# Reordering the start-up of the Mamba section across ScalarE, VectorE and TensorE, and sharing the first scan-input products between two engines

A Trainium2 kernel in raw Bass, reviewed for correctness before it was run.

## The reference

~~~python
import numpy as np
import jax
import jax.numpy as jnp
def _softmax(x, axis=-1):
    return jax.nn.softmax(x, axis=axis)
def _gelu(x):
    return jax.nn.gelu(x, approximate=True)
def _silu(x):
    return jax.nn.silu(x)
def _sigmoid(x):
    return jax.nn.sigmoid(x)
def _layernorm(x, axis=-1, eps=1e-05):
    m = jnp.mean(x, axis=axis, keepdims=True)
    v = jnp.var(x, axis=axis, keepdims=True)
    return (x - m) / jnp.sqrt(v + eps)
def _scatter_add(tgt, idx, src, axis=0):
    return tgt.at[idx].add(src)
def _segment_sum(src, seg, n):
    return jax.ops.segment_sum(src, seg, n)
kernel_name = 'mk_hybrid_d1_jaxref_r4_97693e'
def setup_inputs(seed: int=0):
    np.random.seed(seed)
    _w = jnp.asarray
    def _L0_attn_a_setup():
        import jax, jax.numpy as jnp
        import numpy as np
        NUM_HEADS = 16
        D_MODEL = 256
        HEAD_DIM = D_MODEL // NUM_HEADS
        EPS = 1e-06
        def _feature_map(x):
            return jax.nn.elu(x) + 1.0
        key = jax.random.key(seed)
        ks = jax.random.split(key, 9)
        B, S, D = (4, 2048, D_MODEL)
        scale = 1.0 / np.sqrt(D)
        inputs_q = jax.random.normal(ks[0], (B, S, D), dtype=jnp.float32)
        Wq = jax.random.normal(ks[1], (D, D), dtype=jnp.float32) * scale
        Wk = jax.random.normal(ks[2], (D, D), dtype=jnp.float32) * scale
        Wv = jax.random.normal(ks[3], (D, D), dtype=jnp.float32) * scale
        Wo = jax.random.normal(ks[4], (D, D), dtype=jnp.float32) * scale
        bq = jnp.zeros((D,), jnp.float32)
        bk = jnp.zeros((D,), jnp.float32)
        bv = jnp.zeros((D,), jnp.float32)
        bo = jnp.zeros((D,), jnp.float32)
        return {'inputs_q': inputs_q, 'Wq': Wq, 'bq': bq, 'Wk': Wk, 'bk': bk, 'Wv': Wv, 'bv': bv, 'Wo': Wo, 'bo': bo}
    _L0_attn_a_in = _L0_attn_a_setup()
    def _L0_attn_b_setup():
        import jax, jax.numpy as jnp
        import numpy as np
        D_MODEL, D_STATE, D_CONV, EXPAND = (256, 16, 4, 2)
        D_INNER = EXPAND * D_MODEL
        BATCH, SEQ = (2, 512)
        def _forward(x, in_proj_w, conv_w, conv_b, dt_w, dt_b, A_log, D, B_w, C_w, out_w):
            xz = x @ in_proj_w.T
            xc, z = jnp.split(xz, 2, axis=-1)
            h = jnp.transpose(xc, (0, 2, 1))
            h = jnp.pad(h, ((0, 0), (0, 0), (D_CONV - 1, 0)))
            h = jax.lax.conv_general_dilated(h, conv_w, (1,), 'VALID', dimension_numbers=('NCH', 'OIH', 'NCH'))
            h = h + conv_b[None, :, None]
            u = jnp.transpose(h, (0, 2, 1))
            dt = jnp.clip(jax.nn.sigmoid(u @ dt_w.T + dt_b), 0.0001, 1.0)
            A = -jnp.exp(A_log)
            Bm = u @ B_w.T
            Cm = u @ C_w.T
            u_t = jnp.transpose(u, (1, 0, 2))
            dt_t = jnp.transpose(dt, (1, 0, 2))
            B_t = jnp.transpose(Bm, (1, 0, 2))
            C_t = jnp.transpose(Cm, (1, 0, 2))
            def step(state, inp):
                ut, dtt, bt, ct = inp
                dA = jnp.exp(jnp.clip(dtt[:, :, None] * A, -5.0, 5.0))
                dB = dtt[:, :, None] * bt[:, None, :] * ut[:, :, None]
                state = dA * state + dB + 1e-06
                y = jnp.sum(state * ct[:, None, :], axis=-1) + D * ut
                return (state, y)
            state0 = jnp.zeros((x.shape[0], D_INNER, D_STATE), x.dtype)
            _, ys = jax.lax.scan(step, state0, (u_t, dt_t, B_t, C_t))
            y = jnp.transpose(ys, (1, 0, 2))
            y = y * jax.nn.silu(z)
            return y @ out_w.T
        key = jax.random.key(seed)
        ks = jax.random.split(key, 10)
        inv = lambda n: 1.0 / np.sqrt(n)
        return {'x': jax.random.normal(ks[0], (BATCH, SEQ, D_MODEL), jnp.float32), 'in_proj_w': jax.random.uniform(ks[1], (2 * D_INNER, D_MODEL), jnp.float32, -inv(D_MODEL), inv(D_MODEL)), 'conv_w': jax.random.uniform(ks[2], (D_INNER, D_INNER, D_CONV), jnp.float32, -inv(D_INNER * D_CONV), inv(D_INNER * D_CONV)), 'conv_b': jax.random.uniform(ks[3], (D_INNER,), jnp.float32, -inv(D_INNER * D_CONV), inv(D_INNER * D_CONV)), 'dt_w': jax.random.uniform(ks[4], (D_INNER, D_INNER), jnp.float32, -inv(D_INNER), inv(D_INNER)), 'dt_b': jax.random.uniform(ks[5], (D_INNER,), jnp.float32, -inv(D_INNER), inv(D_INNER)), 'A_log': jax.random.normal(ks[6], (D_INNER, D_STATE), jnp.float32) * 0.01, 'D': jnp.ones((D_INNER,), jnp.float32), 'B_w': jax.random.uniform(ks[7], (D_STATE, D_INNER), jnp.float32, -inv(D_INNER), inv(D_INNER)), 'C_w': jax.random.uniform(ks[8], (D_STATE, D_INNER), jnp.float32, -inv(D_INNER), inv(D_INNER)), 'out_w': jax.random.uniform(ks[9], (D_MODEL, D_INNER), jnp.float32, -inv(D_INNER), inv(D_INNER))}
    _L0_attn_b_in = _L0_attn_b_setup()
    def _L0_ffn_setup():
        import jax, jax.numpy as jnp
        import numpy as np
        B, S, D, H, E = (4, 512, 256, 512, 8)
        key = jax.random.key(seed)
        ks = jax.random.split(key, 8)
        scale = 0.02
        return {'x': jax.random.normal(ks[0], (B, S, D), dtype=jnp.float32), 'Wr': jax.random.normal(ks[1], (D, E), dtype=jnp.float32) * scale, 'br': jnp.zeros((E,), dtype=jnp.float32), 'W1': jax.random.normal(ks[2], (E, D, H), dtype=jnp.float32) * scale, 'b1': jnp.zeros((E, H), dtype=jnp.float32), 'W2': jax.random.normal(ks[3], (E, H, D), dtype=jnp.float32) * scale, 'b2': jnp.zeros((E, D), dtype=jnp.float32)}
    _L0_ffn_in = _L0_ffn_setup()
    _d = {'L0_attn_a_inputs_q': _L0_attn_a_in['inputs_q'], 'L0_attn_a_Wq': _L0_attn_a_in['Wq'], 'L0_attn_a_bq': _L0_attn_a_in['bq'], 'L0_attn_a_Wk': _L0_attn_a_in['Wk'], 'L0_attn_a_bk': _L0_attn_a_in['bk'], 'L0_attn_a_Wv': _L0_attn_a_in['Wv'], 'L0_attn_a_bv': _L0_attn_a_in['bv'], 'L0_attn_a_Wo': _L0_attn_a_in['Wo'], 'L0_attn_a_bo': _L0_attn_a_in['bo'], 'L0_attn_b_in_proj_w': _L0_attn_b_in['in_proj_w'], 'L0_attn_b_conv_w': _L0_attn_b_in['conv_w'], 'L0_attn_b_conv_b': _L0_attn_b_in['conv_b'], 'L0_attn_b_dt_w': _L0_attn_b_in['dt_w'], 'L0_attn_b_dt_b': _L0_attn_b_in['dt_b'], 'L0_attn_b_A_log': _L0_attn_b_in['A_log'], 'L0_attn_b_D': _L0_attn_b_in['D'], 'L0_attn_b_B_w': _L0_attn_b_in['B_w'], 'L0_attn_b_C_w': _L0_attn_b_in['C_w'], 'L0_attn_b_out_w': _L0_attn_b_in['out_w'], 'L0_ffn_Wr': _L0_ffn_in['Wr'], 'L0_ffn_br': _L0_ffn_in['br'], 'L0_ffn_W1': _L0_ffn_in['W1'], 'L0_ffn_b1': _L0_ffn_in['b1'], 'L0_ffn_W2': _L0_ffn_in['W2'], 'L0_ffn_b2': _L0_ffn_in['b2']}
    _x0 = _d['L0_attn_a_inputs_q']
    _d['L0_attn_a_inputs_q'] = jax.random.normal(jax.random.fold_in(jax.random.key(seed), 1), (8, 512, 256), dtype=_x0.dtype)
    del _x0
    return _d
def reference(L0_attn_a_inputs_q, L0_attn_a_Wq, L0_attn_a_bq, L0_attn_a_Wk, L0_attn_a_bk, L0_attn_a_Wv, L0_attn_a_bv, L0_attn_a_Wo, L0_attn_a_bo, L0_attn_b_in_proj_w, L0_attn_b_conv_w, L0_attn_b_conv_b, L0_attn_b_dt_w, L0_attn_b_dt_b, L0_attn_b_A_log, L0_attn_b_D, L0_attn_b_B_w, L0_attn_b_C_w, L0_attn_b_out_w, L0_ffn_Wr, L0_ffn_br, L0_ffn_W1, L0_ffn_b1, L0_ffn_W2, L0_ffn_b2):
    def _L0_attn_a_ref(inputs_q, Wq, bq, Wk, bk, Wv, bv, Wo, bo):
        import jax, jax.numpy as jnp
        import numpy as np
        NUM_HEADS = 16
        D_MODEL = 256
        HEAD_DIM = D_MODEL // NUM_HEADS
        EPS = 1e-06
        def _feature_map(x):
            return jax.nn.elu(x) + 1.0
        B, S, D = inputs_q.shape
        H, Dh = (NUM_HEADS, HEAD_DIM)
        q = (inputs_q @ Wq + bq).reshape(B, S, H, Dh)
        k = (inputs_q @ Wk + bk).reshape(B, S, H, Dh)
        v = (inputs_q @ Wv + bv).reshape(B, S, H, Dh)
        q = _feature_map(q)
        k = _feature_map(k)
        kv = jnp.einsum('bkhd,bkhm->bhdm', k, v)
        out = jnp.einsum('bqhd,bhdm->bqhm', q, kv)
        normalizer = jnp.einsum('bqhd,bkhd->bqh', q, k)
        normalizer = jnp.maximum(normalizer, EPS)
        out = out / normalizer[..., None]
        out = out.reshape(B, S, D)
        return out @ Wo + bo
    def _L0_attn_b_ref(x, in_proj_w, conv_w, conv_b, dt_w, dt_b, A_log, D, B_w, C_w, out_w):
        import jax, jax.numpy as jnp
        import numpy as np
        D_MODEL, D_STATE, D_CONV, EXPAND = (256, 16, 4, 2)
        D_INNER = EXPAND * D_MODEL
        BATCH, SEQ = (2, 512)
        def _forward(x, in_proj_w, conv_w, conv_b, dt_w, dt_b, A_log, D, B_w, C_w, out_w):
            xz = x @ in_proj_w.T
            xc, z = jnp.split(xz, 2, axis=-1)
            h = jnp.transpose(xc, (0, 2, 1))
            h = jnp.pad(h, ((0, 0), (0, 0), (D_CONV - 1, 0)))
            h = jax.lax.conv_general_dilated(h, conv_w, (1,), 'VALID', dimension_numbers=('NCH', 'OIH', 'NCH'))
            h = h + conv_b[None, :, None]
            u = jnp.transpose(h, (0, 2, 1))
            dt = jnp.clip(jax.nn.sigmoid(u @ dt_w.T + dt_b), 0.0001, 1.0)
            A = -jnp.exp(A_log)
            Bm = u @ B_w.T
            Cm = u @ C_w.T
            u_t = jnp.transpose(u, (1, 0, 2))
            dt_t = jnp.transpose(dt, (1, 0, 2))
            B_t = jnp.transpose(Bm, (1, 0, 2))
            C_t = jnp.transpose(Cm, (1, 0, 2))
            def step(state, inp):
                ut, dtt, bt, ct = inp
                dA = jnp.exp(jnp.clip(dtt[:, :, None] * A, -5.0, 5.0))
                dB = dtt[:, :, None] * bt[:, None, :] * ut[:, :, None]
                state = dA * state + dB + 1e-06
                y = jnp.sum(state * ct[:, None, :], axis=-1) + D * ut
                return (state, y)
            state0 = jnp.zeros((x.shape[0], D_INNER, D_STATE), x.dtype)
            _, ys = jax.lax.scan(step, state0, (u_t, dt_t, B_t, C_t))
            y = jnp.transpose(ys, (1, 0, 2))
            y = y * jax.nn.silu(z)
            return y @ out_w.T
        return _forward(x, in_proj_w, conv_w, conv_b, dt_w, dt_b, A_log, D, B_w, C_w, out_w)
    def _L0_ffn_ref(x, Wr, br, W1, b1, W2, b2):
        import jax, jax.numpy as jnp
        import numpy as np
        B, S, D, H, E = (4, 512, 256, 512, 8)
        d = x.shape[-1]
        tokens = x.reshape(-1, d)
        logits = tokens @ Wr + br
        probs = jax.nn.softmax(logits, axis=-1)
        expert = jnp.argmax(probs, axis=-1)
        max_prob = jnp.take_along_axis(probs, expert[:, None], axis=-1)
        h = jax.nn.relu(jnp.einsum('td,edh->teh', tokens, W1) + b1[None])
        y = jnp.einsum('teh,ehd->ted', h, W2) + b2[None]
        out = jnp.take_along_axis(y, expert[:, None, None], axis=1)[:, 0, :]
        return (out * max_prob).reshape(x.shape)
    x = L0_attn_a_inputs_q
    x = x + _L0_attn_a_ref(_layernorm(x, axis=-1), L0_attn_a_Wq, L0_attn_a_bq, L0_attn_a_Wk, L0_attn_a_bk, L0_attn_a_Wv, L0_attn_a_bv, L0_attn_a_Wo, L0_attn_a_bo)
    x = x + _L0_ffn_ref(_layernorm(x, axis=-1), L0_ffn_Wr, L0_ffn_br, L0_ffn_W1, L0_ffn_b1, L0_ffn_W2, L0_ffn_b2)
    x = x + _L0_attn_b_ref(_layernorm(x, axis=-1), L0_attn_b_in_proj_w, L0_attn_b_conv_w, L0_attn_b_conv_b, L0_attn_b_dt_w, L0_attn_b_dt_b, L0_attn_b_A_log, L0_attn_b_D, L0_attn_b_B_w, L0_attn_b_C_w, L0_attn_b_out_w)
    x = x + _L0_ffn_ref(_layernorm(x, axis=-1), L0_ffn_Wr, L0_ffn_br, L0_ffn_W1, L0_ffn_b1, L0_ffn_W2, L0_ffn_b2)
    return x
_drawn_inputs = setup_inputs
def setup_inputs(seed=0):
    import zlib
    import numpy as np
    out = dict(_drawn_inputs(seed))
    spreads = {'L0_attn_a_bq': (0.0, 0.8),
     'L0_attn_a_bk': (0.0, 0.8),
     'L0_attn_a_bv': (0.0, 0.1),
     'L0_attn_a_bo': (0.0, 0.1),
     'L0_attn_b_D': (1.0, 0.6),
     'L0_ffn_br': (0.0, 0.1),
     'L0_ffn_b1': (0.0, 0.641),
     'L0_ffn_b2': (0.0, 0.1)}
    factors = {'L0_attn_a_Wq': 6.376,
     'L0_attn_a_Wk': 3.379,
     'L0_attn_b_conv_b': 8.0,
     'L0_attn_b_dt_w': 8.0,
     'L0_attn_b_dt_b': 8.0,
     'L0_attn_b_A_log': 8.0,
     'L0_attn_b_B_w': 8.0,
     'L0_attn_b_C_w': 7.845}
    for name, (base, spread) in spreads.items():
        noise = np.random.default_rng([zlib.crc32(name.encode()), seed]).standard_normal(out[name].shape)
        drawn = base * np.exp(spread * noise) if base else spread * noise
        out[name] = jnp.asarray(drawn.astype(out[name].dtype))
    for name, factor in factors.items():
        out[name] = (out[name] * factor).astype(out[name].dtype)
    return out
~~~

## The kernel before

This version passed the check below.

Parts that the change does not touch are left out, as marked.

~~~python
from contextlib import ExitStack
import concourse.bass as bass
from concourse import mybir
P = 128
BATCH, SEQ, D = 8, 512, 256
TOK = BATCH * SEQ
NCH = TOK // P
CPB = SEQ // P
KD = D // P
HEAD = 16
HPT = P // HEAD
E, HID = 8, 512
KH = HID // P
DI, NS, TAPS = 512, 16, 4
KI = DI // P
TILES = NCH + E - 1
TURNS = TILES // 2
XB = 8
XT = XB // 2
PAD = TAPS - 1
HALF = SEQ // 2
TURN_OF = ((0, 0), (0, 1), (1, 1), (1, 0))
PARTS, BOTH_END = 3 * len(TURN_OF), len(TURN_OF) - 1
LN_EPS, NORM_EPS = 1e-5, 1e-6
# ... lines 25 to 28 left out
ALU = mybir.AluOpType
ACT = mybir.ActivationFunctionType
AX = mybir.AxisListType
ds = bass.DynSlice
RC, RA, AHEAD = 2, 5, 3
XN = 2
SLOTS = NS * KI
LINKS = NS // 2 - 1
CONV_AT = ((0, 1, 2, 2, 3, 4, 5, 6), (7, 8, 8, 10, 11, 12, 13, 14), (14, 15, 16, 17, 18, 20, 21, 21), (22, 23, 24, 26, 28, 29, 30, 30))
UT_AT = (12, 19, 25, 34)
OUT_AT = ((23, 25, 25, 26, 28, 29, 32, 33), (38, 39, 41, 43, 43, 47, 49, 49))
BC_AT = (19, 23, 27, 34)
DT_AT = ((33, 34, 36, 36), (37, 38, 39, 40), (43, 44, 45, 47), (48, 49, 50, 51))
DTT_AT = (40, 44, 50, 55)
BT_AT = 41
SPIN_AT = (59, 61, 62)
C_STORE = 10
Z_AT = ((52, 53), (54, 55), (56, 57), (58, 59))
XT_AT = (52, 53, 55, 57)
UC_AT = (10, 18, 25, 32)
UTC_AT = (12, 21, 31, 36)
BCC_AT = 35
TH_AT = (37, 41, 47, 52)
ZTH_AT = (54, 56, 58, 60)
NORM_AFTER = (9, 10, 11, 12)
XTC_AT = (61, 63)
ADD_AT = ((7, 8, 10, 15), (12, 14, 14, 17))
FINAL_AT = (13, 15, 17, 21)
UPDATE_AT = (34, 50)
STAT_AT = (36, 38, 58, 63)
SKIP_AT = (3, 5, 8, 16)
CLIP_AT = (38, 42, 48, 52)
WT_AT = (40, 45, 51, 56)
BTC_AT = 44
GATE_AT = (55, 57, 59, 61)
XT_BANK, CONV_BANK, UT_BANK, OUT_BANK = (0, 7), (0, 1, 0, 1), (0, 1, 0, 1), (4, 5)
BC_BANK, BT_BANK, DT_BANK, DTT_BANK, Z_BANK, Y_BANK = 7, 7, (0, 1, 0, 1), (0, 1, 0, 1), (4, 5, 4, 5), (4, 5, 7, 4)
SCAN_BANK = (2, 3, 6)
DT_FIRST = (2, 3, 4, 5)
TAP_BANK = (7, 1, 0, 1, 0, 1, 0, 1)
AT_BANKS = ((6, 0, 3), (7, 3, 3), (1, 6, 2))
RING, WR = 4, 4
EARLY = 8
FEED_ORDER = (tuple(range(BATCH)), (4, 5, 0, 1, 2, 3, 6, 7))
FEED_PAIR = ([((0, 4), (5, 2), (1, 3))[i % 3] for i in range(BATCH)], [(0, 1)] * BATCH)
FEED_AT = (2, 10, 18, 26, 34, 42, 53)
BACK_AT = (1, 2, 5, 6)
IN_LAST = len(FEED_AT)
Z_END, ZTH_END, GATE_END = ((48, 48), (49, 49), (55, 55), (57, 57)), (50, 51, 57, 59), (51, 52, 58, 60)
SUM_AT = (58, 60, 60, 62), (61, 62, 63, 63)
Z_LAST, Y_LAST, OUT_LAST = (7, 4, 7, 4), (5, 0, 1, 7), (2, 3, 6, 4)
def h_buffers():
    free, use = [0.0] * 7, []
    for b in range(BATCH):
        for n in range(NS):
            start = SLOTS * b + KI * n
            i = min(range(7), key=lambda j: (free[j] > start, free[j]))
            free[i] = start + 14.0 if n >= 2 else SLOTS * (b + 1) + (16.0, 18.0)[n]
            use.append(i)
    return use
H = h_buffers()
H_LAST = [max((j for j in range(i) if H[j] == H[i]), default=None) for i in range(BATCH * NS)]
CEIL = 1.5 * 2 ** 30
V_TOK, V_PMAX, NV = 0, 1, 2
ROW = D + 2
RUN = NCH + 1
COLS = 40
GROUP = 8
C_ID, C_TRI, C_ONE, C_BLK = 0, P, 2 * P, 3 * P
C_RST = 4 * P
C_DESC = C_RST + E * RUN
C_IOTA = C_DESC + E
C_TOK = C_IOTA + COLS
C_LANE = C_TOK + NCH
C_ALL = C_LANE + P
def build(nc, T):
    with ExitStack() as ctx:
        sems = {}
        def S(name):
            if name not in sems:
                sems[name] = ctx.enter_context(nc.semaphore(name))
            return sems[name]
        def sb(name, shape, dt=F32):
            return ctx.enter_context(nc.sbuf_tensor(name, shape, dt))
# ... lines 113 to 132 left out
        far_flag = sb("far_flag", [P, 1], I32)
        m_bt = [sb(f"m_bt{i}", [P, CPB, NS]) for i in range(2)]
        wr = sb("wr", [P, KD, E])
        br = sb("br", [P, E])
        b1t = sb("b1t", [P, E, KH])
        tile_e = sb("tile_e", [P, COLS], I32)
        AR = 34850
# ... lines 140 to 152 left out
        FEED = fs.at
# ... lines 154 to 206 left out
        m_xt = [s.take(KD * (SEQ + PAD)).rearrange("p (k t) -> p k t", k=KD) for _ in range(2)]
        m_wt = [s.take(CPB * DI).rearrange("p (c d) -> p c d", c=CPB) for _ in range(2)]
        m_dbt = [s.take(CPB * DI).rearrange("p (c d) -> p c d", c=CPB) for _ in range(2)]
        m_a = [s.take(SEQ) for _ in range(RA)]
        m_h = [s.take(KI * SEQ).rearrange("p (k t) -> p k t", k=KI) for _ in range(5)]
# ... lines 212 to 218 left out
        m_bc = s.take(SEQ)
        m_xn = m_bc.rearrange("p (c d) -> p c d", c=XN)
        halves = [[w.rearrange("p c d -> p (c d)")[:, i * KD * SEQ:(i + 1) * KD * SEQ].rearrange("p (k t) -> p k t", k=KD)
                   for i in range(2)] for w in (m_wt[0], m_dbt[0])]
        staged = [w[:, i * CPB * D:(i + 1) * CPB * D].rearrange("p (c d) -> p c d", c=CPB)
                  for w in (m_dt[0].rearrange("p k t -> p (k t)"), u_raw[0]) for i in range(2)]
# ... lines 225 to 227 left out
        ps = [ctx.enter_context(nc.psum_tensor(f"ps{i}", [P, 512], F32)) for i in range(8)]
        xs = [nc.dram_tensor(f"rows{r}", (TOK + 1, ROW), F32, kind="Internal").ap() for r in range(2)]
        c_rows = [nc.dram_tensor(f"c_rows{i}", (NS, SEQ), F32, kind="Internal").ap() for i in range(2)]
        x_mid = nc.dram_tensor("residual", (TOK, D), F32, kind="Internal").ap()
# ... lines 232 to 251 left out
        LD_FFN = 16 * (E + 1)
        @block.sync
        def _(sp):
# ... lines 255 to 311 left out
            for b in range(BATCH):
                sp.wait_ge(S("m_cst"), 16 * (b + 1))
                for n in range(NS):
# ... lines 315 to 336 left out
                    if b == BATCH - 1 and n in BACK_AT:
                        k = BACK_AT.index(n)
                        sp.wait_ge(S("f1_rows"), 16 * RING)
                        sp.wait_ge(S("m_exp"), SLOTS * (BATCH - 1))
                        if k >= 2:
                            sp.wait_ge(S("m_y0"), KI * (BATCH - 1))
# ... lines 343 to 352 left out
        def _(g):
# ... lines 354 to 397 left out
            for s in range(2):
                g.tensor_tensor(xd_first[:, s], m_xt[0][:, :, PAD + 1 - 2 * s:PAD + SEQ - 2 * s:2],
                                m_xt[0][:, :, PAD:PAD + SEQ - 1:2], ALU.subtract).then_inc(S("m_xd"), 1)
            def m_norm(n, c):
                if c == 0:
                    g.wait_ge(S("m_cst"), 16 * n)
                    g.wait_ge(S("m_btr"), n)
                    if n >= RING:
                        g.wait_ge(S("ld_again"), 16 * (n - RING + 1))
                if c >= XN:
                    g.wait_ge(S("m_xct"), CPB * n + c - XN + 1)
                i = CPB * n + c
                g.tensor_scalar(m_xn[:, c % XN, :], x[:, kept(n) + c, :], rstd[:, i:i + 1], nw[2][:, i:i + 1],
                                ALU.mult, ALU.add).then_inc(S("m_xn"), 1)
            def c_product(i):
# ... lines 413 to 423 left out
            for i in range(BATCH * NS - 1):
                c_product(i)
                if i % NS in NORM_AFTER and i // NS < BATCH - 2:
                    for c in range(CPB):
                        if i % NS == NORM_AFTER[c]:
                            m_norm(i // NS + 2, c)
                if i % NS >= 2 and i < BATCH * NS - 4:
                    add_on(i)
# ... lines 432 to 436 left out
        def _(a):
# ... lines 438 to 516 left out
            def feed(r):
# ... lines 518 to 543 left out
                H = TILES // 2
# ... lines 545 to 559 left out
            for n in range(4, KD * TAPS):
                tap_copy(n)
            def m_norm(n, c):
                if c == 0:
                    a.wait_ge(S("m_stat0"), min(n, 1) + 1)
# ... lines 565 to 567 left out
                    if n >= RING:
                        a.wait_ge(S("ld_again"), 16 * (n - RING + 1))
                if c >= XN:
                    a.wait_ge(S("m_xct"), CPB * n + c - XN + 1)
                i = CPB * n + c
                a.activation(m_xn[:, c % XN, :], x[:, kept(n) + c, :], ACT.Identity, bias=nw[2][:, i:i + 1],
                             scale=rstd[:, i:i + 1]).then_inc(S("m_xn"), 1)
            def m_xtcopy(n, k):
# ... lines 576 to 594 left out
            def m_utevac(n, o):
                a.wait_ge(S("m_utr"), KI * n + o + 1)
                a.activation(m_wt[n % 2][:, :, o * P:(o + 1) * P],
                             ps[UT_BANK[o]][:, :].rearrange("p (c d) -> p c d", c=CPB), ACT.Copy)\
                    .then_inc(S("m_utc"), 1)
            def m_thevac(n, o):
                dt = dt_bank(n, o)[:, :]
                a.wait_ge(S("m_dmm"), KI * n + o + 1)
                a.activation(dt, dt, ACT.Tanh, bias=mvec[:, 1, o:o + 1], scale=0.5).then_inc(S("m_th"), 1)
            def m_zevac(b, o):
                a.wait_ge(S("m_zmm"), KI * b + o + 1)
                if b:
                    a.wait_ge(S("m_omm"), 2 * b)
                a.activation(m_sz[:, o, :], z_bank(b, o)[:, :], ACT.Tanh, scale=0.5).then_inc(S("m_zth"), 1)
            def m_skip(b, k):
                if k < 2:
                    a.wait_ge(S("m_sz"), KI * (b + 1))
                if k == 2:
                    a.wait_ge(S("m_xtc"), KD * min(b + 3, BATCH))
                    if b == 0:
                        a.wait_ge(S("m_btc"), 2)
                if k == 3:
                    a.wait_ge(S("m_y"), KI * b + 1)
                a.activation(ps[Y_BANK[k]][:, :], m_u[b % 2][:, k, :], ACT.Copy, scale=mvec[:, 2, k:k + 1])\
                    .then_inc(S("m_y0"), 1)
            def m_decay(g):
                b, n, k = g // SLOTS, g % SLOTS // KI, g % KI
                if n == 0:
                    a.wait_ge(S("m_dt1"), KI * b + k + 1)
                if g >= RA:
                    a.wait_ge(S("m_scan"), g - RA + 1)
                a.activation(m_a[g % RA], m_dt[b % 2][:, k, :], ACT.Exp, scale=a_neg[:, k, n:n + 1])\
                    .then_inc(S("m_exp"), 1)
            def m_input(i, c):
                b, n = i // NS, i % NS
                if n == 0 and c == 0:
                    a.wait_ge(S("m_wt"), KI * (b + 1))
                    a.wait_ge(S("m_btc"), b + 1)
                if i >= 2:
                    a.wait_ge(S("m_tr"), KI * (i - 1))
                a.activation(m_dbt[i % 2][:, c, :], m_wt[b % 2][:, c, :], ACT.Copy, bias=1e-6,
                             scale=m_bt[b % 2][:, c, n:n + 1]).then_inc(S("m_dbt"), 1)
            def m_pre(n, q):
                if q in UC_AT:
                    m_uevac(n, UC_AT.index(q))
                if q in UTC_AT:
                    m_utevac(n, UTC_AT.index(q))
                if q == BCC_AT:
                    m_bchi(n)
                if q in TH_AT:
                    m_thevac(n, TH_AT.index(q))
                if n < BATCH - 1 and q in XTC_AT:
                    m_xtcopy(n + 1, XTC_AT.index(q))
            a.wait_ge(S("m_zero"), 2)
            a.wait_ge(S("m_stat0"), 1)
            a.wait_ge(S("m_aexp"), 3)
            for c in range(CPB):
                m_norm(0, c)
            for k in range(KD):
                m_xtcopy(0, k)
            for o in range(KI):
                if o:
                    m_utevac(0, o - 1)
                m_both(o)
            m_utevac(0, KI - 1)
            m_bchi(0)
            for o in range(KI):
                m_thevac(0, o)
                if o == 2:
                    for k in range(KD):
                        m_decay(k)
            for g in range(KD, AHEAD):
                m_decay(g)
            for c in range(XN):
                m_norm(1, c)
            for c in range(CPB):
                m_input(0, c)
            for c in range(XN, CPB):
                m_norm(1, c)
            for k in range(KD):
                m_xtcopy(1, k)
            for b in range(BATCH):
                for q in range(SLOTS):
                    g = SLOTS * b + q
                    if g + AHEAD < SLOTS * BATCH:
                        m_decay(g + AHEAD)
                    if g + KI < SLOTS * BATCH:
                        m_input(g // KI + 1, q % KI)
                    if b and q in SKIP_AT:
                        m_skip(b - 1, SKIP_AT.index(q))
                    if b < BATCH - 1:
                        m_pre(b + 1, q)
                    else:
                        for i in range(IN_LAST):
                            for k in range(KD):
                                if q == FEED_AT[i] + 1 + k:
                                    x_copy(1, i, k)
                            if q == FEED_AT[i] + 6:
                                raw_copy(1, i)
                    zth_at = ZTH_END if b == BATCH - 1 else ZTH_AT
                    if q in zth_at:
                        m_zevac(b, zth_at.index(q))
            for i in range(IN_LAST, BATCH):
                for k in range(KD):
                    x_copy(1, i, k)
                raw_copy(1, i)
            feed(1)
        @block.vector
        def _(v):
            chain = S("v_chain")
            count = [0]
            def link(ins):
                count[0] += 1
                ins.then_inc(chain, 1)
                v.wait_ge(chain, count[0])
            def row_stats(c):
                return v.bn_stats(out=stats[:, row(c), :].rearrange("p a s -> p (a s)"),
                                  in_=x[:, row(c), :].rearrange("p a d -> p (a d)"))
            def layer_norm_scales(lo=0, hi=NCH, done=0):
                me, m2e, mo, m2o = [stats[:, lo:hi, i] for i in (1, 2, 4, 5)]
                d, q, var, t = [w[:, lo:hi] for w in nw]
                v.tensor_tensor(d, me, mo, ALU.subtract)
                v.tensor_tensor(q, me, mo, ALU.add)
                link(v.tensor_tensor(t, m2e, m2o, ALU.add))
                v.tensor_scalar(mean[:, lo:hi], q, 0.5, None, ALU.mult)
                link(v.tensor_scalar(var, t, 1.0 / D, LN_EPS, ALU.mult, ALU.add))
                link(v.tensor_tensor(q, d, d, ALU.mult))
                link(v.scalar_tensor_tensor(out=d, in0=q, scalar=0.25, in1=var, op0=ALU.mult, op1=ALU.add))
                y = rstd[:, lo:hi]
                link(v.tensor_scalar(y.bitcast(I32), d.bitcast(I32), -0.5, 1597463007.0, ALU.mult, ALU.add))
                for i in range(3):
                    link(v.tensor_tensor(q, y, y, ALU.mult))
                    link(v.scalar_tensor_tensor(out=t, in0=q, scalar=-0.5, in1=d, op0=ALU.mult, op1=ALU.mult))
                    last = v.scalar_tensor_tensor(out=y, in0=t, scalar=1.5, in1=y, op0=ALU.add, op1=ALU.mult)
                    if i == 2 and done:
                        last.then_inc(S("f_scales"), 1)
                        v.wait_ge(S("f_scales"), done)
                    else:
                        link(last)
            def ln_apply(out, c):
# ... lines 735 to 951 left out
            def m_join(o):
# ... lines 953 to 955 left out
                v.tensor_tensor(u, ps[CONV_BANK[o]][:, :].rearrange("p (s t) -> p t s", s=2),
                                u[:, :, 1].unsqueeze(2).to_broadcast([P, HALF, 2]), ALU.add).then_inc(S("m_u"), 1)
            def m_clip(n, o):
                v.wait_ge(S("m_th"), KI * n + o + 1)
                v.tensor_scalar(m_dt[n % 2][:, o, :], dt_bank(n, o)[:, :], 1.0, 2e-4, ALU.add, ALU.max).then_inc(S("m_dt1"), 1)
            def m_btcopy(n):
                v.wait_ge(S("m_btr"), n + 1)
                v.tensor_copy(m_bt[n % 2][:, :, :], ps[BT_BANK][:, :].rearrange("p (c j) -> p c j", c=CPB)[:, :, 0:NS])\
                    .then_inc(S("m_btc"), 1)
            def m_weigh(n, o):
                w = m_wt[n % 2][:, :, o * P:(o + 1) * P]
                v.wait_ge(S("m_dtr"), KI * n + o + 1)
                v.wait_ge(S("m_utc"), KI * n + o + 1)
                dt = (ps[DTT_BANK[o]] if n else dt_bank(n, o))[:, :].rearrange("p (c d) -> p c d", c=CPB)
                v.scalar_tensor_tensor(out=w, in0=dt, scalar=0.5, in1=w, op0=ALU.mult, op1=ALU.mult).then_inc(S("m_wt"), 1)
            def m_gate(b, o):
                v.wait_ge(S("m_zth"), KI * b + o + 1)
# ... lines 973 to 997 left out
            def m_stat(b, c):
                v.wait_ge(S("m_xupd"), 2 * b + c // 2 + 1)
                v.bn_stats(out=stats[:, place(b) + c, :], in_=x[:, kept(b) + c, :]).then_inc(S("m_stat"), 1)
            def m_pre(n, q):
                if q in CLIP_AT:
                    m_clip(n, CLIP_AT.index(q))
                if q == BTC_AT:
                    m_btcopy(n)
                if q in WT_AT:
                    m_weigh(n, WT_AT.index(q))
            def m_scan(g, clip):
                b, n, k = g // SLOTS, g % SLOTS // KI, g % KI
                if clip:
                    v.wait_ge(S("m_exp"), g + 1)
                    v.tensor_scalar(m_a[g % RA], m_a[g % RA], 0.006737946999085467, 148.4131591025766,
                                    ALU.max, ALU.min).then_inc(S("m_clip"), 1)
                    v.wait_ge(S("m_clip"), g + 1)
                v.wait_ge(S("m_tr"), g + 1)
                v.wait_ge(S("m_exp"), g + 1)
# ... lines 1017 to 1022 left out
            def m_last_product(k):
                v.wait_ge(S("m_scan"), SLOTS * BATCH)
                v.wait_ge(S("m_c_end"), 16)
                h = m_h[H[NS * BATCH - 1]][:, k, :]
# ... lines 1027 to 1029 left out
                h = m_h[H[NS * BATCH - 1]][:, k, :]
                return v.tensor_tensor(h, h, m_h[H[NS * BATCH - 3]][:, k, :], ALU.add)
            def m_last_skip(k):
                v.wait_ge(S("m_ysum"), k + 1)
                v.scalar_tensor_tensor(out=ps[Y_LAST[k]][:, :], in0=m_u[(BATCH - 1) % 2][:, k, :], scalar=mvec[:, 2, k:k + 1],
                                       in1=ps[Y_LAST[k]][:, :], op0=ALU.mult, op1=ALU.add).then_inc(S("m_y0"), 1)
            def m_last_add(k):
                v.wait_ge(S("m_y0"), KI * (BATCH - 1) + k + 1)
                v.tensor_tensor(ps[Y_LAST[k]][:, :], ps[Y_LAST[k]][:, :], m_h[H[NS * BATCH - 1]][:, k, :], ALU.add)\
                    .then_inc(S("m_add1"), 1)
            def m_last_final(k):
                v.wait_ge(S("m_add1"), KI * (BATCH - 1) + k + 1)
                v.wait_ge(S("m_sz"), KI * (BATCH - 1) + k + 1)
                v.scalar_tensor_tensor(out=m_sz[:, k, :], in0=ps[Y_LAST[k]][:, :], scalar=0.5, in1=m_sz[:, k, :],
                                       op0=ALU.mult, op1=ALU.mult).then_inc(S("m_y"), 1)
            def m_last_update(c):
                done = 2 * (BATCH - 1) + c + 1
                v.wait_ge(S("m_omm"), done)
                xv = x[:, kept(BATCH - 1) + c, :]
                v.tensor_tensor(xv, ps[OUT_LAST[c]][:, 0:D], xv, ALU.add).then_inc(S("m_xupd"), 1)
            def m_last_stat(c):
                v.wait_ge(S("m_xupd"), 2 * (BATCH - 1) + c + 1)
                v.bn_stats(out=stats[:, place(BATCH - 1) + c, :], in_=x[:, kept(BATCH - 1) + c, :]).then_inc(S("m_stat"), 1)
            def m_close(b, q):
                for k in range(KI):
                    if q == ADD_AT[0][k]:
                        m_add_even(b, k)
                for k in range(KI):
                    if q == ADD_AT[1][k]:
                        m_add_odd(b, k)
                for k in range(KI):
                    if q == FINAL_AT[k]:
                        m_final(b, k)
            def m_all(clip):
                for b in range(BATCH):
                    for q in range(SLOTS):
                        m_scan(SLOTS * b + q, clip)
                        if b:
                            m_close(b - 1, q)
                        if b < BATCH - 1:
                            m_pre(b + 1, q)
                        if b and q in UPDATE_AT:
                            m_update(b - 1, UPDATE_AT.index(q), OUT_BANK[UPDATE_AT.index(q)])
                        if b and q in STAT_AT:
                            m_stat(b - 1, STAT_AT.index(q))
                        gate_at = GATE_END if b == BATCH - 1 else GATE_AT
                        if q in gate_at:
                            m_gate(b, gate_at.index(q))
            v.wait_ge(S("ld_mid1"), 16 * (BATCH - 1))
            for c in range(CPB, NCH // 2):
                row_stats(c)
            m_join(0)
            for c in range(NCH // 2, NCH - 1):
                row_stats(c)
            link(row_stats(NCH - 1))
            m_join(1)
            layer_norm_scales(CPB, NCH)
            shifts(CPB, NCH)
            m_join(2)
            m_join(3)
            for q in range(SLOTS):
                m_pre(0, q)
            binds = v.value_load(far_flag[0:1, 0:1], min_val=0, max_val=P * KI * NS)
            with v.If(binds > 0):
                m_all(True)
            with v.Else():
                m_all(False)
            for k in range(KI):
                last = m_last_product(k)
            link(last)
            for k in range(KI):
                last = m_last_pair(k)
            link(last)
            for k in range(KI + 1):
                if k < KI:
                    m_last_skip(k)
                if k:
                    m_last_final(k - 1)
                if k < KI:
                    m_last_add(k)
            for c in range(CPB + 1):
                if c < CPB:
                    m_last_update(c)
                if c:
                    m_last_stat(c - 1)
            feed(1, "m_stat", NCH)
        @block.tensor
        def _(t):
            def turned(bank, src, k, n):
                return t.transpose(bank, src[:, k * P:(k + 1) * P], ident)
            def a_turn(b):
                t.wait_ge(S("a_xn"), b + 1)
                if not (isinstance(b, int) and b == 0):
                    t.wait_ge(S("a_xt"), b)
                for k in range(KD):
                    for c in range(CPB):
                        last = turned(ps[k][:, c * P:(c + 1) * P], a_xn[:, c, :], k, c)
                last.then_inc(S("a_tr"), 1)
            def a_query(b):
                t.wait_ge(S("a_xt"), b + 1)
                for m in range(KD):
                    for k in range(KD):
                        last = t.matmul(ps[2 + m][:, :], wqkv[:, k, m * P:(m + 1) * P], a_xt[:, k, :],
                                        start=(k == 0), stop=(k == KD - 1))
                last.then_inc(S("a_q"), 1)
            def a_keyvalue(b):
                for c in range(CPB):
                    if c >= 2:
                        t.wait_ge(S("a_kb"), CPB * b + c - 1)
                    for k in range(KD):
                        last = t.matmul(ps[4 + c % 2][:, :], a_xt[:, k, c * P:(c + 1) * P], wqkv[:, k, D:3 * D],
                                        start=(k == 0), stop=(k == KD - 1))
                    last.then_inc(S("a_kvp"), 1)
            def a_attend(b):
                t.wait_ge(S("a_qf"), b + 1)
                t.wait_ge(S("a_mask"), b + 1)
                if not (isinstance(b, int) and b == 0):
                    t.wait_ge(S("a_xadd"), b)
                for bank, u0, n in AT_BANKS:
                    for u in range(u0, u0 + n):
                        c, k = u // KD, u % KD
                        at = (u - u0) * (P + HPT)
# ... lines 1152 to 1195 left out
            def x_turn(r, i):
# ... lines 1197 to 1201 left out
                else:
# ... lines 1203 to 1206 left out
                    if i == 0:
                        t.wait_ge(S("m_wt"), KI * BATCH)
                    elif i < IN_LAST:
                        t.wait_ge(S("f_raw"), BATCH + i)
                    else:
                        t.wait_ge(S("m_scan"), SLOTS * BATCH)
                for c in range(CPB):
                    if r and b == BATCH - 1 and c:
# ... lines 1215 to 1264 left out
            def feed(r):
# ... lines 1266 to 1318 left out
                H = TILES // 2
# ... lines 1320 to 1338 left out
            t.wait_ge(S("tapw"), TAPS * KD)
            def m_turn(n, c):
                t.wait_ge(S("m_xn"), CPB * n + c + 1)
                if n == 1 and c == 0:
                    t.wait_ge(S("m_utc"), KI)
                if n and c == 0:
                    t.wait_ge(S("m_btc"), n)
                if n >= 2 and c == 0:
                    t.wait_ge(S("m_wt"), KI * (n - 1) + 3)
                for k in range(KD):
                    last = turned(ps[XT_BANK[k]][:, c * P:(c + 1) * P], m_xn[:, c % XN, :], k, c)
                last.then_inc(S("m_xct"), 1)
            def m_conv_first(o, i):
# ... lines 1352 to 1374 left out
            def m_conv(n, o, i):
# ... lines 1376 to 1379 left out
                if o == 1 and i == 0 and n >= 2:
                    t.wait_ge(S("m_wt"), KI * n)
                if o >= 2 and i == 0:
                    t.wait_ge(S("m_utc"), KI * n + o - 1)
# ... lines 1384 to 1402 left out
            def m_dtmm(n, o, k):
                if n == 0:
                    t.wait_ge(S("m_u"), k + 1)
                elif k == 0:
# ... lines 1407 to 1410 left out
                    if o >= 2:
                        t.wait_ge(S("m_wt"), KI * n + o - 1)
                mm = t.matmul(dt_bank(n, o)[:, :], dtw[:, k, o * P:(o + 1) * P], m_u[n % 2][:, k, :],
                              start=(k == 0), stop=(k == KI - 1))
                if k == KI - 1:
                    mm.then_inc(S("m_dmm"), 1)
            def m_bturn(n):
# ... lines 1418 to 1421 left out
                last.then_inc(S("m_btr"), 1)
            def m_dturn(n, o):
                t.wait_ge(S("m_dt1"), KI * n + o + 1)
                for c in range(CPB):
                    last = t.transpose((ps[DTT_BANK[o]] if n else dt_bank(n, o))[:, c * P:(c + 1) * P], m_dt[n % 2][:, o, c * P:(c + 1) * P], ident)
                last.then_inc(S("m_dtr"), 1)
            def m_zmm(b, o, k):
# ... lines 1429 to 1431 left out
                if b < BATCH - 1 and k == 0:
                    if o < 2 and b:
                        t.wait_ge(S("m_xupd"), 2 * (b - 1) + o + 1)
                    if o < 2 and not b:
                        t.wait_ge(S("m_wt"), KI)
                    if o >= 2:
                        t.wait_ge(S("m_sz"), KI * b + o - 1)
# ... lines 1439 to 1451 left out
            def m_spread(g):
                b, n, k = g // SLOTS, g % SLOTS // KI, g % KI
                if k == 0:
                    t.wait_ge(S("m_dbt"), g + CPB)
                if g >= 3:
                    t.wait_ge(S("m_scan"), g - 2)
                for c in range(CPB):
                    last = turned(ps[SCAN_BANK[g % 3]][:, c * P:(c + 1) * P], m_dbt[g // KI % 2][:, c, :], k, c)
                last.then_inc(S("m_tr"), 1)
            def m_prep(n, q):
# ... lines 1462 to 1470 left out
                for o in range(KI):
# ... lines 1472 to 1474 left out
                    if q == DTT_AT[o]:
                        m_dturn(n, o)
                if q == BT_AT:
                    m_bturn(n)
                for c in range(CPB):
                    if n < BATCH - 1 and q == XT_AT[c]:
                        m_turn(n + 1, c)
            def m_late(b, q):
                for h in range(2):
                    for i in range(2 * KI):
                        if b and q == OUT_AT[h][i]:
                            m_out(b - 1, h, i)
                for o in range(KI):
                    for k in range(KD):
                        if q == (Z_END if b == BATCH - 1 else Z_AT)[o][k]:
                            m_zmm(b, o, k)
            def y_sum(buffer, k, start, stop):
                mm = t.matmul(ps[Y_LAST[k]][:, :], ident, m_h[buffer][:, k, :], start=start, stop=stop)
                if stop:
                    mm.then_inc(S("m_ysum"), 1)
            def m_spin(b, q):
                t.wait_ge(S("m_wt"), KI * (b + 2))
                for _ in range(SPIN_AT.count(q)):
                    t.matmul(ps[DTT_BANK[KI - 1]][:, :], ones, cst[:, 0:4 * P], start=True, stop=True)
            first, end = NS * (BATCH - 1), NS * BATCH
            def m_sum(q):
                if q == SUM_AT[0][0]:
                    t.wait_ge(S("m_xupd"), 2 * (BATCH - 1))
                    t.wait_ge(S("m_chain0"), chained(end - 6))
                if q == SUM_AT[0][1]:
                    t.wait_ge(S("f_raw"), BATCH + IN_LAST)
                if q == SUM_AT[0][3]:
                    t.wait_ge(S("m_sz"), KI * BATCH - 1)
                if q == SUM_AT[1][0]:
                    t.wait_ge(S("m_cp"), end - 3)
                for k in range(KI):
                    if q == SUM_AT[0][k]:
                        y_sum(H[first], k, True, False)
                for k in range(KI):
                    if q == SUM_AT[1][k]:
                        y_sum(H[end - 4], k, False, False)
            t.wait_ge(S("weights"), 2)
            t.matmul(ps[6][:, 0:1], ones, far_sum[:, :], start=True, stop=True).then_inc(S("by_ones"), 1)
            for c in range(CPB):
                m_turn(0, c)
            for o in range(KI):
                for i in range(PARTS):
                    m_conv_first(o, i)
                    if o and i == PARTS // 2:
                        m_uturn(0, o - 1)
                        m_bcmm(0, o - 1)
            for o in range(2):
                for k in range(KI - 1):
                    m_dtmm(0, o, k)
            m_uturn(0, KI - 1)
            m_bcmm(0, KI - 1)
            for o in range(2):
                m_dtmm(0, o, KI - 1)
            for k in range(KI):
                m_dtmm(0, 2, k)
            m_bturn(0)
            m_dturn(0, 0)
            for k in range(KI):
                m_dtmm(0, 3, k)
            for o in range(1, KI):
                m_dturn(0, o)
            for c in range(CPB):
                m_turn(1, c)
            for b in range(BATCH):
                for q in range(SLOTS):
                    g = SLOTS * b + q
                    m_spread(g)
                    m_late(b, q)
                    if b < BATCH - 1:
                        m_prep(b + 1, q)
                        if q in SPIN_AT:
                            m_spin(b, q)
                        continue
                    for i in range(IN_LAST):
                        if q == FEED_AT[i]:
                            x_turn(1, i)
                        if q == FEED_AT[i] + 4:
                            logits(1, i)
                    m_sum(q)
            t.wait_ge(S("m_chain1"), chained(end - 5))
            for k in range(KI):
                y_sum(H[first + 1], k, False, False)
            t.wait_ge(S("m_cp"), end - 1)
            for k in range(KI):
                y_sum(H[end - 2], k, False, True)
            t.wait_ge(S("f_raw"), 2 * BATCH - 1)
            for k in range(KI):
                t.wait_ge(S("m_y"), KI * (BATCH - 1) + k + 1)
                for c in range(CPB):
                    mm = t.matmul(ps[OUT_LAST[c]][:, 0:D], m_sz[:, k, c * P:(c + 1) * P], outw[:, k, :],
                                  start=(k == 0), stop=(k == KI - 1))
                    if k == KI - 1:
                        mm.then_inc(S("m_omm"), 1)
            x_turn(1, BATCH - 1)
            logits(1, BATCH - 1)
            feed(1)
def kernel(**inputs):
    import numpy as np
    import concourse.bacc as bacc
    from concourse import mybir as mb
    from concourse.bass_utils import run_bass_kernel_spmd as run
    def a(name):
        return np.asarray(inputs[name])
    def cols(v):
        return v.reshape(-1, P).T
    cst = np.zeros((P, C_ALL), np.float32)
    i = np.arange(P)
    cst[:, C_ID:C_ID + P] = i[:, None] == i
    cst[:, C_TRI:C_TRI + P] = i[:, None] <= i
    cst[:, C_ONE:C_ONE + P] = 1
    cst[:, C_BLK:C_BLK + P] = i[:, None] // HEAD == i // HEAD
    cst[:, C_RST:C_RST + E * RUN] = np.arange(E * RUN) % RUN != 0
    cst[:, C_DESC:C_DESC + E] = E - np.arange(E)
    cst[:, C_IOTA:C_IOTA + COLS] = np.arange(COLS) * P + CEIL
    cst[:, C_LANE:C_LANE + P] = -i
    cst[:, C_TOK:C_TOK + NCH] = np.arange(NCH) * P + i[:, None] - TOK
    B = "L0_attn_b_"
    arrays = {
        "cst": cst,
        "x": a("L0_attn_a_inputs_q"),
        "Wq": a("L0_attn_a_Wq"), "Wk": a("L0_attn_a_Wk"), "Wv": a("L0_attn_a_Wv"), "Wo": a("L0_attn_a_Wo"),
        "bq": cols(a("L0_attn_a_bq")),
# ... lines 1602 to 1617 left out
    for name, v in arrays.items():
        v = np.ascontiguousarray(v)
        feed[f"in_{name}"] = v
        T[name] = nc.dram_tensor(f"in_{name}", v.shape, mb.dt.from_np(v.dtype), kind="ExternalInput").ap()
    T["out"] = nc.dram_tensor("out_x", (BATCH, SEQ, D), mb.dt.float32, kind="ExternalOutput").ap()
# ... lines 1623 to 1626 left out
~~~

## The change

The change shortens the prologue before the first selective-scan step. ScalarE starts the normalisation of batch 1 before the last dt evacuation, and TensorE interleaves the dt transposes with the remaining dt matmuls and the batch-1 turns. VectorE gets an explicit order of clips and weighings for batch 0. It also computes chunks 2 and 3 of the first `m_dbt[0]`, so that ScalarE makes only chunks 0 and 1 before it enters the main loop.

~~~diff
--- before.py
+++ after.py
@@ -657,21 +657,21 @@
                     m_utevac(0, o - 1)
                 m_both(o)
             m_utevac(0, KI - 1)
             m_bchi(0)
-            for o in range(KI):
+            for o in range(KI - 1):
                 m_thevac(0, o)
-                if o == 2:
-                    for k in range(KD):
-                        m_decay(k)
+            for k in range(KD):
+                m_decay(k)
+            for c in range(XN):
+                m_norm(1, c)
+            m_thevac(0, KI - 1)
             for g in range(KD, AHEAD):
                 m_decay(g)
-            for c in range(XN):
-                m_norm(1, c)
-            for c in range(CPB):
-                m_input(0, c)
             for c in range(XN, CPB):
                 m_norm(1, c)
+            for c in range(CPB // 2):
+                m_input(0, c)
             for k in range(KD):
                 m_xtcopy(1, k)
             for b in range(BATCH):
                 for q in range(SLOTS):
@@ -1086,10 +1086,22 @@
             layer_norm_scales(CPB, NCH)
             shifts(CPB, NCH)
             m_join(2)
             m_join(3)
-            for q in range(SLOTS):
-                m_pre(0, q)
+            m_clip(0, 0)
+            m_clip(0, 1)
+            m_btcopy(0)
+            m_weigh(0, 0)
+            m_clip(0, 2)
+            m_weigh(0, 1)
+            m_weigh(0, 2)
+            m_clip(0, 3)
+            m_weigh(0, 3)
+            v.wait_ge(S("m_wt"), KI)
+            v.wait_ge(S("m_btc"), 1)
+            for c in range(CPB // 2, CPB):
+                v.tensor_scalar(m_dbt[0][:, c, :], m_wt[0][:, c, :], m_bt[0][:, c, 0:1], 1e-6, ALU.mult, ALU.add)\
+                    .then_inc(S("m_dbt"), 1)
             binds = v.value_load(far_flag[0:1, 0:1], min_val=0, max_val=P * KI * NS)
             with v.If(binds > 0):
                 m_all(True)
             with v.Else():
@@ -1535,11 +1547,15 @@
             m_bturn(0)
             m_dturn(0, 0)
             for k in range(KI):
                 m_dtmm(0, 3, k)
-            for o in range(1, KI):
-                m_dturn(0, o)
-            for c in range(CPB):
+                if k == 1:
+                    m_dturn(0, 1)
+            m_dturn(0, 2)
+            for c in range(XN):
+                m_turn(1, c)
+            m_dturn(0, 3)
+            for c in range(XN, CPB):
                 m_turn(1, c)
             for b in range(BATCH):
                 for q in range(SLOTS):
                     g = SLOTS * b + q
~~~

## The check

The check is the build for the chip, then a run in the instruction-level simulator with its race detector on. The run must end, and the outputs must be finite and agree with the reference within bounds. The ways it can end:

A. it passes
B. a data race: two accesses to the same memory (SBUF, PSUM or DRAM) that nothing orders, a PSUM bank conflict among them
C. a semaphore race: a wait that different increments can meet, or an increment or clear that is not ordered with a wait and can change what the wait sees
D. deadlock or hang: instructions wait on each other for ever, whether the build finds the cycle, the simulator stops, or the run times out
E. NaN or inf turns up in an output or on the way
F. wrong values: finite, but they differ from the reference by more than the check allows
G. a read of memory that was never written or still holds another tile's data, or an access out of bounds
H. the build refuses the kernel: no space, an operand or instruction that the hardware rules do not allow, or a check of the builder such as low-precision accumulation
I. the chip stops the program with an error

## The review, before the run

**New order, deadlock.** The three queues were traced together.
- TensorE runs `m_dturn(0, 0)` (needs `m_dt1`>=1), `m_dtmm(0, 3, 0..1)`, `m_dturn(0, 1)` (>=2), `m_dtmm(0, 3, 2..3)`, `m_dturn(0, 2)` (>=3), turns 0 and 1 of batch 1, `m_dturn(0, 3)` (>=4), then turns 2 and 3.
- VectorE's third clip needs only `m_th`>=3, `m_btr`>=1, `m_dtr`>=1 and `m_utc`>=1, all available by then.
- ScalarE reaches `m_thevac(0, 3)` after `m_norm(1, 0..1)`. Those shown waits do not depend on that evacuation.
- `m_norm(1, 2)` needs `m_xct`>=5, given by `m_turn(1, 0)`, which needs `m_xn`>=5 and `m_btc`>=1. No cycle appears.

**PSUM.** With n = 0 the dt banks are 2, 3, 4, 5.
- `m_dturn(0, 1)` writes bank 3 while the open `m_dtmm(0, 3, *)` group sits in bank 5, so the group is undisturbed.
- Each dturn overwrites its bank only after the matching clip (`m_dt1`).
- The batch-1 turns use banks 0 and 7, guarded by `m_utc`>=4 and `m_btc`>=1. Safe.

**VectorE arithmetic.** `tensor_scalar(..., m_bt[0][:, c, 0:1], 1e-6, ALU.mult, ALU.add)` equals the activation with scale `m_bt` and bias 1e-6. Its inputs are fenced by `v.wait_ge(S("m_wt"), KI)` and `v.wait_ge(S("m_btc"), 1)`. Shapes and dtypes agree. All four chunks of `m_dbt[0]` still get a writer.

**Old contents of `m_dbt[0]`.** It is also a half buffer for the second feed, which uses it only after the scan. `m_weigh(0, 3)` waits for the fourth dturn, which TensorE issues after the first convolution's matmuls. Likely safe.

**The count on `m_dbt`.** This place deserves the least trust. Before, ScalarE was the only incrementer, so `m_spread(0)` with `t.wait_ge(S("m_dbt"), g + CPB)` (4) meant its first four products. Now the stream is split:
- ScalarE: `m_input(0, 0)`, `m_input(0, 1)`, the two `m_xtcopy(1, k)`, then the main loop.
- VectorE: chunks 2 and 3, two increments.

At q = 0 ScalarE runs `m_decay(3)`, which waits for `m_dt1`>=4. That clip precedes the VectorE products. It then runs `m_input(1, 0)`. With i = 1 neither the n == 0 wait nor `if i >= 2` applies, so `m_dbt` can reach 3 from ScalarE alone.

At q = 1 `m_decay(4)` has no `m_scan` wait, since 4 < RA = 5. `m_input(1, 1)` then takes the semaphore to 4. Only at q = 2 does `m_decay(5)` stop on `m_scan`>=1.

So the value 4 can be met by {A(0,0), A(0,1), V2, V3}, by {A(0,0), A(0,1), A(1,0), A(1,1)}, or by a mixture with one V. In the last two, TensorE would transpose chunk 2 or 3 of `m_dbt[0]` before VectorE has written it.

Nothing in the shown code orders VectorE's two products before `m_input(1, 0)` or `m_input(1, 1)`. Their only signal is `m_dbt` itself, and no shown ScalarE line waits on it. The `m_xtcopy` body is hidden, but it is unchanged from a version in which VectorE had no such work.

Timing probably hides this. VectorE needs well under a microsecond for two 512-column products, while ScalarE has two activations, two copies, a decay and an input ahead of it. The values would then be right in the simulated order, but the race detector judges ordering. The other shared counters visible here, such as `m_xn` (ScalarE, then GpSimd) and `m_y0` (ScalarE, then VectorE), hand over behind waits; this one does not.

The same fault could be reported as a data race on `m_dbt[0]`, between VectorE's write and TensorE's read. If the two products finish first in the simulated run, the ambiguous wait is the more natural report. A separate semaphore for the VectorE half would close it.

Chances: A 12%, B 9%, C 72%, D 3%, E 1%, F 1%, G 1%, H 1%, I 0%.

Forecast: C

## The result

The version failed with a semaphore race.

~~~text
SemaphoreRace: PE (I-17898) waits for semaphore $214 m_dbt >= 4, which can be met by Activation (I-3478) (incremented it to 1), DVE (I-7981) (incremented it to 2), Activation (I-3479) (incremented it to 3), DVE (I-7982) (incremented it to 4) and also by Activation (I-3478) (incremented it to 1), Activation (I-3479) (incremented it to 3), Activation (I-3486) (incremented it to 5), Activation (I-3488) (incremented it to 6): on hardware the wait may pass after either.
~~~

## The repair

A later version passed the same check. Against the failing version:

~~~diff
--- before.py
+++ after.py
@@ -1094,19 +1094,19 @@
             m_clip(0, 2)
             m_weigh(0, 1)
             m_weigh(0, 2)
             m_clip(0, 3)
             m_weigh(0, 3)
             v.wait_ge(S("m_wt"), KI)
             v.wait_ge(S("m_btc"), 1)
             for c in range(CPB // 2, CPB):
                 v.tensor_scalar(m_dbt[0][:, c, :], m_wt[0][:, c, :], m_bt[0][:, c, 0:1], 1e-6, ALU.mult, ALU.add)\
-                    .then_inc(S("m_dbt"), 1)
+                    .then_inc(S("m_dbt0"), 1)
             binds = v.value_load(far_flag[0:1, 0:1], min_val=0, max_val=P * KI * NS)
             with v.If(binds > 0):
                 m_all(True)
             with v.Else():
                 m_all(False)
             for k in range(KI):
                 last = m_last_product(k)
             link(last)
             for k in range(KI):
@@ -1458,19 +1458,21 @@
                     t.wait_ge(S("m_sz"), KI * (b + 1))
                 c, k = 2 * h + i // KI, i % KI
                 mm = t.matmul(ps[OUT_BANK[h]][:, (c % 2) * D:(c % 2) * D + D], m_sz[:, k, c * P:(c + 1) * P],
                               outw[:, k, :], start=(k == 0), stop=(k == KI - 1))
                 if i == 2 * KI - 1:
                     mm.then_inc(S("m_omm"), 1)
             def m_spread(g):
                 b, n, k = g // SLOTS, g % SLOTS // KI, g % KI
                 if k == 0:
-                    t.wait_ge(S("m_dbt"), g + CPB)
+                    t.wait_ge(S("m_dbt"), g + CPB - CPB // 2)
+                if g == 0:
+                    t.wait_ge(S("m_dbt0"), CPB // 2)
                 if g >= 3:
                     t.wait_ge(S("m_scan"), g - 2)
                 for c in range(CPB):
                     last = turned(ps[SCAN_BANK[g % 3]][:, c * P:(c + 1) * P], m_dbt[g // KI % 2][:, c, :], k, c)
                 last.then_inc(S("m_tr"), 1)
             def m_prep(n, q):
                 for o in range(KI):
                     for i in range(TAPS * KD):
                         if q == CONV_AT[o][i]:
~~~

## Which parts matter

Each of these was run through the same check:

- only the part of the repair at lines 1103 to 1103 (from `.then_inc(S("m_dbt"), 1)`) of the failing version: failed with a data race ("RaceCondition: Single-core race (core 0) / READ(arena) without proper synchronization with prior op WRITE(arena) which is DVE instruction #599, but this READ is only synchronized with DVE instructions through #598. / Prior Instruction I-7981 : DVE TensorScalarPtr wait:S[m_btc]>=1 out=[dt.float32@arena_set+17420:[[34850, 128], [1, 512]]] in=[dt.float32@arena_set+13324:[[34850, 128], [1, 512]], dt.float32@m_bt0_set+32:[[64, 128], [1, 1]], 0.000001] op0=AluOpType.mult reverse0=False op1=AluOpType.add reverse1=False apply_transpose=False is_tensor_scalar_add")
- only the part of the repair at lines 1467 to 1467 (from `t.wait_ge(S("m_dbt"), g + CPB)`) of the failing version: failed with a semaphore race, as before

## Why

**The fault.** `m_dbt` counts finished chunks of the scan input. Before the change only ScalarE incremented it, so `t.wait_ge(S("m_dbt"), g + CPB)` in `m_spread` named exact products. At g = 0 it meant the first four `m_input` calls.

The change leaves `for c in range(CPB // 2): m_input(0, c)` on ScalarE and gives chunks 2 and 3 of `m_dbt[0]` to VectorE. VectorE's products end in `.then_inc(S("m_dbt"), 1)`, the same semaphore. The wait stayed at 4.

**How 4 can be reached.** ScalarE's next `m_dbt` increments come from the main loop:
- At q = 0, `m_decay(3)` needs `m_dt1` >= 4. That comes from `m_clip(0, 3)`, which VectorE issues before its two products.
- `m_input(1, 0)` then has no wait at all: n is 1 and i is 1.
- At q = 1, `m_decay(4)` has no `m_scan` wait because 4 < RA. `m_input(1, 1)` is again free.
- The first stop is `m_decay(5)` at q = 2, which waits for `m_scan` >= 1.

So ScalarE alone can raise the semaphore to 4 with neither of VectorE's two increments. The message shows this. A wait for 4 is `m_spread(0)`, because the next wait at k == 0 is for 8. I-3478 and I-3479 are ScalarE's first two increments, `m_input(0, 0)` and `m_input(0, 1)`. I-3486 and I-3488 are its third and fourth, `m_input(1, 0)` and `m_input(1, 1)`. I-7981 reads `m_bt0_set+32`, which is 2 × NS, so it is chunk 2, and I-7982 is chunk 3.

In the simulated order the two VectorE products supplied values 2 and 4, and ScalarE's later pair supplied 5 and 6. That order happened to be the intended one; the checker objects that the pair making 5 and 6 could have met the wait instead.

**The repair.** It has two pieces, and the runs show that neither suffices alone.
- VectorE's increments move to `m_dbt0`. With only this piece, `m_dbt` has a single incrementer again, but its 4 now means the four ScalarE products. No wait covers VectorE's writes, and the check reports a data race on I-7981. By count that version would also have 510 increments against a last wait of 512 (g = 508), so it could not finish (not run that far).
- The wait becomes `g + CPB - CPB // 2`, plus `t.wait_ge(S("m_dbt0"), CPB // 2)` at g == 0. With only this piece the semaphore race remains, because both engines still raise `m_dbt`.

Together they cure the fault. At g = 4i the wait asks for 4i + 2, which is exactly ScalarE's 2 chunks of i = 0 plus 4 for each later i. VectorE's half has its own count. Spreads 1 to 3 follow spread 0 on the same queue. The reuse of `m_dbt[0]` by `m_input(2, c)` waits for `m_tr` >= 4, which comes after those spreads.

The repair contains nothing else. The reordering on ScalarE, VectorE and TensorE stays as it was in the version that passed.

**Not settled.** The message of the second partial run is not printed. That run's description also does not say whether it included the `m_dbt0` wait. How close the two engines come on a chip is not shown.

## On a chip

It could do harm: if ScalarE's third and fourth increments land before VectorE's products finish, TensorE can transpose old bytes of chunk 2 or 3 of `m_dbt[0]`, which gives wrong scan inputs for batch 0, state 0, and nothing in the shown code would report it. This rests on the code and on the Trainium skill's "Trainium Architecture — The Big Picture", which says that engines run in parallel and synchronize only through semaphores. The simulated order was the intended one, and no chip run is shown, so how often it would happen is unknown.

## The review in hindsight

The review named the cause and the letter. The deciding step was to follow ScalarE past the prologue: "since 4 < RA = 5. `m_input(1, 1)` then takes the semaphore to 4". It worked out the shown waits between the shared products and the fourth ScalarE increment and found none that depends on VectorE's products; the hidden body of `m_xtcopy` it set aside as unchanged. It listed the same two sets of increments that the tool printed, and proposed the separate semaphore that the repair uses.

It also expected that the simulated order would be right and that the ambiguous wait would be reported before a data race. The message agrees with both.

One small flaw: "VectorE needs well under a microsecond for two 512-column products" is not worked out. The skill's "VectorE: DVE Perf Modes" gives 1227 ns for 2048 fp32 elements in the 2× mode. With its fixed term of about 150 cycles, two 512-column products come to roughly 0.85 µs, and more at 1×. The forecast did not rest on this.

## What to carry to other kernels

When part of a counted job moves to another engine, look at every wait on that job's semaphore: a count that two engines raise does not say which of them has finished, unless waits hold back every later increment until the count has been met. Follow the first engine forward to see whether its later increments can fill in for the missing ones before a wait that depends on the moved part stops it. Give the moved part its own semaphore and, in the same edit, lower the old thresholds and add a wait on the new one. Here either half of that edit alone still failed.
